# A change to a kernel

A Trainium2 kernel in Tile. Each change is traced through the code before it is run; then its result is given, and at the end why.

## The kernel

This version passes the check below.

~~~python
from contextlib import ExitStack
import concourse.bass as bass
import concourse.tile as tile
from concourse import mybir
from concourse.masks import make_block_diagonal, make_identity
from concourse._compat import with_exitstack
F32 = mybir.dt.float32
AF = mybir.ActivationFunctionType
ALU = mybir.AluOpType
AX = mybir.AxisListType
PSUM = bass.MemoryType.PSUM
HEADS = 8
EPS = 1e-5
UR = 4
BR = 12
PE_CHUNK = 3
PE_BANDS = (1, 3, 5, 6, 7)
DMA_TAPS = (1, 2)
@with_exitstack
def tile_restormer_block(
    ctx: ExitStack,
    tc: tile.TileContext,
    x: bass.AP,
    ln1_w: bass.AP,
    ln1_b: bass.AP,
    wq: bass.AP,
    wk: bass.AP,
    wv: bass.AP,
    wp: bass.AP,
    ln2_w: bass.AP,
    ln2_b: bass.AP,
    w_in: bass.AP,
    w_dw: bass.AP,
    w_out: bass.AP,
    out: bass.AP,
):
    nc = tc.nc
    B, C, H, W = x.shape
    P = 128
    HID = w_in.shape[0]
    NCH = HID // P
    NB, NU, UPB = H // BR, H // UR, BR // UR
    UT = UR * W
    TPU = UT // P
    NTOK = H * W
    HP, WP = H + 2, W + 2
    D = C // HEADS
    assert C == P and UT % P == 0 and H % BR == 0 and NCH == 4
    xv = x.rearrange("b c h w -> b c (h w)")
    ov = out.rearrange("b c h w -> b c (h w)")
    const = ctx.enter_context(tc.tile_pool(name="const", bufs=1))
    xpool = ctx.enter_context(tc.tile_pool(name="xpool", bufs=6))
    x1pool = ctx.enter_context(tc.tile_pool(name="x1pool", bufs=3))
    p_tr = ctx.enter_context(tc.tile_pool(name="p_tr", bufs=3, space=PSUM))
    p_h = ctx.enter_context(tc.tile_pool(name="p_h", bufs=2, space=PSUM))
    p_o = ctx.enter_context(tc.tile_pool(name="p_o", bufs=2, space=PSUM))
    p_g = ctx.enter_context(tc.tile_pool(name="p_g", bufs=1, space=PSUM))
    xbs, x1s = {}, {}
    def load_band(i, b):
        t = x1pool.tile([P, BR * W], F32, tag="x1", name=f"x1_{i}_{b}")
        nc.sync.dma_start(out=t, in_=xv[i, :, b * BR * W : (b + 1) * BR * W])
        x1s[i, b] = t
    def load_residual(i, b):
        t = xpool.tile([P, BR * W], F32, tag="xb", name=f"xb_{i}_{b}")
        nc.sync.dma_start(out=t, in_=xv[i, :, b * BR * W : (b + 1) * BR * W])
        xbs[i, b] = t
    ident = const.tile([P, P], F32, name="ident")
    make_identity(nc, ident)
    blocks = const.tile([P, P], F32, name="blocks")
    make_block_diagonal(nc, blocks, D)
    ones = const.tile([P, 1], F32, name="ones")
    nc.gpsimd.memset(ones, 1.0)
    mhalf = const.tile([P, 4], F32, name="mhalf")
    nc.gpsimd.memset(mhalf, -0.5)
    def column(v, name):
        t = const.tile([P, 1], F32, name=name)
        nc.scalar.dma_start(out=t, in_=v.rearrange("(c o) -> c o", o=1))
        return t
    w1, b1 = column(ln1_w, "w1"), column(ln1_b, "b1")
    w2, b2 = column(ln2_w, "w2"), column(ln2_b, "b2")
    wv_sb = const.tile([P, P], F32, name="wv_sb")
    nc.scalar.dma_start(out=wv_sb, in_=wv)
    dw = const.tile([P, NCH, 9], F32, name="dw")
    nc.scalar.dma_start(out=dw, in_=w_dw.rearrange("(n p) o kh kw -> p n (o kh kw)", p=P))
    wqkT = const.tile([P, 2 * P], F32, name="wqkT")
    cqk = const.tile([1, 2 * P], F32, name="cqk")
    wpT = const.tile([P, P], F32, name="wpT")
    winT = const.tile([P, NCH, P], F32, name="winT")
    woutT = const.tile([P, NCH, P], F32, name="woutT")
    comp = const.tile([P, 9, P], F32, name="comp")
    for b in range(2):
        load_band(0, b)
    with tc.tile_pool(name="setup", bufs=1) as sp, tc.tile_pool(name="setup2", bufs=2) as sp2:
        wqk_sb = sp.tile([P, 2, P], F32, name="wqk_sb")
        nc.scalar.dma_start(out=wqk_sb[:, 0, :], in_=wq)
        nc.scalar.dma_start(out=wqk_sb[:, 1, :], in_=wk)
        wp_sb = sp.tile([P, P], F32, name="wp_sb")
        nc.scalar.dma_start(out=wp_sb, in_=wp)
        win_sb = sp.tile([P, NCH, P], F32, name="win_sb")
        nc.scalar.dma_start(out=win_sb, in_=w_in.rearrange("(n p) c kh kw -> p n (c kh kw)", p=P))
        wout_sb = sp.tile([P, HID], F32, name="wout_sb")
        nc.scalar.dma_start(out=wout_sb, in_=w_out.rearrange("c j kh kw -> c (j kh kw)"))
        def transposed(dst, src):
            pt = p_tr.tile([P, P], F32, tag="tr", name="pt")
            nc.tensor.transpose(pt, src, ident)
            nc.vector.tensor_copy(dst, pt)
        wqkT0 = sp.tile([P, 2 * P], F32, name="wqkT0")
        for z in range(2):
            transposed(wqkT0[:, z * P : (z + 1) * P], wqk_sb[:, z, :])
        nc.vector.tensor_scalar(wqkT, wqkT0, w1, None, ALU.mult)
        pc = p_tr.tile([1, 2 * P], F32, tag="tr", name="pc")
        nc.tensor.matmul(pc, lhsT=b1, rhs=wqkT0, start=True, stop=True)
        nc.vector.tensor_copy(cqk, pc)
        transposed(wpT, wp_sb)
        for n in range(NCH):
            transposed(winT[:, n, :], win_sb[:, n, :])
            transposed(woutT[:, n, :], wout_sb[:, n * P : (n + 1) * P])
        for t in range(9):
            wt = sp2.tile([P, P], F32, tag="wt", name="wt")
            nc.vector.tensor_scalar(
                wt, win_sb[:, PE_CHUNK, :], dw[:, PE_CHUNK, t : t + 1], None, ALU.mult
            )
            transposed(comp[:, t, :], wt)
    pad = ctx.enter_context(tc.tile_pool(name="pad", bufs=1))
    xns = [pad.tile([P, HP, WP], F32, tag=f"xn{k}", name=f"xn{k}") for k in range(min(B, 2))]
    for xn in xns:
        nc.gpsimd.memset(xn[:, 0, :], 0.0)
        nc.gpsimd.memset(xn[:, HP - 1, :], 0.0)
        nc.gpsimd.memset(xn[:, 1 : HP - 1, 0:1], 0.0)
        nc.gpsimd.memset(xn[:, 1 : HP - 1, WP - 1 : WP], 0.0)
    small = ctx.enter_context(tc.tile_pool(name="small", bufs=4))
    xhp = ctx.enter_context(tc.tile_pool(name="xhp", bufs=3))
    att = ctx.enter_context(tc.tile_pool(name="att", bufs=1))
    keep = ctx.enter_context(tc.tile_pool(name="keep", bufs=2))
    h1p = ctx.enter_context(tc.tile_pool(name="h1p", bufs=3))
    prp = ctx.enter_context(tc.tile_pool(name="prp", bufs=3))
    h3p = ctx.enter_context(tc.tile_pool(name="h3p", bufs=2 * NCH))
    def interior(i, u):
        return xns[i % 2][:, 1 + u * UR : 1 + (u + 1) * UR, 1 : 1 + W]
    def rows(t):
        return t.rearrange("p (r w) -> p r w", w=W)
    def x_unit(i, u, of=xbs):
        b, s = divmod(u, UPB)
        return of[i, b][:, s * UT : (s + 1) * UT]
    def normalised(xt, name):
        pT = p_tr.tile([P, TPU, P], F32, tag="tr", name=f"pT_{name}")
        for j in range(TPU):
            nc.tensor.transpose(pT[:, j, :], xt[:, j * P : (j + 1) * P], ident)
        st = small.tile([P, TPU, 6], F32, tag="st", name=f"st_{name}")
        mv = small.tile([P, TPU, 2], F32, tag="mv", name=f"mv_{name}")
        for j in range(TPU):
            nc.vector.bn_stats(st[:, j, :], pT[:, j, :])
            nc.vector.bn_aggr(mv[:, j, :], st[:, j, :])
        ve = small.tile([P, TPU], F32, tag="ve", name=f"ve_{name}")
        nc.vector.tensor_scalar(ve, mv[:, :, 1], EPS, None, ALU.add)
        rstd = small.tile([P, TPU], F32, tag="rstd", name=f"rstd_{name}")
        nc.gpsimd.tensor_tensor(rstd, ve, mhalf[:, :TPU], ALU.pow)
        nb = small.tile([P, TPU], F32, tag="nb", name=f"nb_{name}")
        nc.vector.scalar_tensor_tensor(nb, mv[:, :, 0], -1.0, rstd, ALU.mult, ALU.mult)
        zT = xhp.tile([P, TPU, P], F32, tag="zT", name=f"zT_{name}")
        for j in range(TPU):
            nc.scalar.activation(
                zT[:, j, :], pT[:, j, :], AF.Identity,
                bias=nb[:, j : j + 1], scale=rstd[:, j : j + 1],
            )
        pB = p_tr.tile([P, UT], F32, tag="tr", name=f"pB_{name}")
        for j in range(TPU):
            nc.tensor.transpose(pB[:, j * P : (j + 1) * P], zT[:, j, :], ident)
        return zT, pB
    grams, sums, mats = {}, {}, {}
    def ln1_unit(i, u):
        if u == 0:
            grams[i] = p_g.tile([P, P], F32, tag="g", name=f"g_{i}")
            sums[i] = keep.tile([P, NU], F32, tag="sums", name=f"sums_{i}")
        zT, pB = normalised(x_unit(i, u, x1s), f"a{i}_{u}")
        for j in range(TPU):
            nc.tensor.matmul(
                grams[i], lhsT=zT[:, j, :], rhs=zT[:, j, :],
                start=(u == 0 and j == 0), stop=(u == NU - 1 and j == TPU - 1),
            )
        nc.scalar.activation(
            interior(i, u), rows(pB), AF.Identity, accum_out=sums[i][:, u : u + 1]
        )
    def attention(i):
        places = dict(gsb="ma", kq="ma", em="ma", y="ma", e="mb", a="mb", mT="mb")
        def sb(shape, tag, pool=att):
            return pool.tile(shape, F32, tag=places.get(tag, tag), name=f"{tag}_{i}")
        def ps(shape, tag):
            return p_tr.tile(shape, F32, tag="tr", name=f"{tag}_{i}")
        s = sb([P, 1], "s")
        nc.vector.tensor_reduce(s, sums[i], AX.X, ALU.add)
        g = sb([P, P], "gsb")
        nc.vector.tensor_copy(g, grams[i])
        ps_s = ps([1, P], "ps_s")
        nc.tensor.matmul(ps_s, lhsT=s, rhs=ident, start=True, stop=True)
        srow = sb([1, P], "srow")
        nc.vector.tensor_copy(srow, ps_s)
        ps_u = ps([P, 2 * P], "ps_u")
        nc.tensor.matmul(ps_u, lhsT=g, rhs=wqkT, start=True, stop=False)
        nc.tensor.matmul(ps_u, lhsT=srow, rhs=cqk, start=False, stop=True)
        u = sb([P, 2 * P], "u")
        nc.vector.tensor_copy(u, ps_u)
        ps_r = ps([1, 2 * P], "ps_r")
        nc.tensor.matmul(ps_r, lhsT=s, rhs=wqkT, start=True, stop=True)
        srqk = sb([1, 2 * P], "srqk")
        nc.vector.scalar_tensor_tensor(srqk, cqk, float(NTOK), ps_r, ALU.mult, ALU.add)
        prod = sb([P, 2 * P], "prod")
        nc.vector.tensor_mul(prod, u, wqkT)
        prow = sb([1, 2 * P], "prow")
        nc.vector.tensor_mul(prow, srqk, cqk)
        ps_n = ps([P, 2], "ps_n")
        for z in range(2):
            zs = slice(z * P, (z + 1) * P)
            nc.tensor.matmul(ps_n[:, z : z + 1], lhsT=prod[:, zs], rhs=ones, start=True, stop=False)
            nc.tensor.matmul(
                ps_n[:, z : z + 1], lhsT=prow[:, zs], rhs=ones[0:1, :], start=False, stop=True
            )
        n2 = sb([P, 2], "n2")
        nc.vector.tensor_scalar(n2, ps_n, 1e-24, None, ALU.max)
        rn = sb([P, 2], "rn")
        nc.gpsimd.tensor_tensor(rn, n2, mhalf[:, :2], ALU.pow)
        rq = sb([P, 1], "rq")
        nc.vector.tensor_scalar(rq, rn[:, 0:1], float(D) ** -0.5, None, ALU.mult)
        ps_kq = ps([P, P], "ps_kq")
        nc.tensor.matmul(ps_kq, lhsT=u[:, P:], rhs=wqkT[:, :P], start=True, stop=False)
        nc.tensor.matmul(ps_kq, lhsT=srqk[:, P:], rhs=cqk[:, :P], start=False, stop=True)
        kq = sb([P, P], "kq")
        nc.vector.tensor_scalar(kq, ps_kq, rn[:, 1:2], None, ALU.mult)
        ps_qk = ps([P, P], "ps_qk")
        nc.tensor.transpose(ps_qk, kq, ident)
        e = sb([P, P], "e")
        nc.scalar.activation(e, ps_qk, AF.Exp, scale=rq)
        em = sb([P, P], "em")
        nc.vector.tensor_mul(em, e, blocks)
        den = sb([P, 1], "den")
        nc.vector.tensor_reduce(den, em, AX.X, ALU.add)
        rden = sb([P, 1], "rden")
        nc.vector.reciprocal(rden, den)
        a = sb([P, P], "a")
        nc.vector.tensor_scalar(a, em, rden, None, ALU.mult)
        ps_y = ps([P, P], "ps_y")
        nc.tensor.matmul(ps_y, lhsT=a, rhs=wpT, start=True, stop=True)
        y = sb([P, P], "y")
        nc.vector.tensor_copy(y, ps_y)
        ps_m = ps([P, P], "ps_m")
        nc.tensor.matmul(ps_m, lhsT=wv_sb, rhs=y, start=True, stop=True)
        mT = sb([P, P], "mT")
        nc.vector.tensor_copy(mT, ps_m)
        mwT = sb([P, P], "mwT", keep)
        nc.vector.tensor_scalar(mwT, ps_m, w1, None, ALU.mult)
        ps_d = ps([P, 1], "ps_d")
        nc.tensor.matmul(ps_d, lhsT=mT, rhs=b1, start=True, stop=True)
        d = sb([P, 1], "d", keep)
        nc.vector.tensor_copy(d, ps_d)
        mats[i] = mwT, d
    def ln2_unit(i, u):
        mwT, d = mats[i]
        pm = p_h.tile([P, UT], F32, tag="h", name=f"pm_{i}_{u}")
        nc.tensor.matmul(rows(pm), lhsT=mwT, rhs=interior(i, u), start=True, stop=True)
        xt = x_unit(i, u)
        nc.vector.scalar_tensor_tensor(xt, pm, d, xt, ALU.add, ALU.add)
        _, pB = normalised(xt, f"b{i}_{u}")
        nc.scalar.activation(interior(i, u), rows(pB), AF.Identity, bias=b2, scale=w2)
    def composite(g):
        return g % NB in PE_BANDS
    def prepare(g, n, job):
        i, b = divmod(g, NB)
        xn, r0 = xns[i % 2], b * BR
        h1 = job["h1"] = h1p.tile([P, BR + 2, WP], F32, tag="h1", name=f"h1_{g}_{n}")
        for r in range(0, BR + 2, 5):
            k = min(5, BR + 2 - r)
            ph = p_h.tile([P, k, WP], F32, tag="h", name=f"ph_{g}_{n}_{r}")
            nc.tensor.matmul(
                ph, lhsT=winT[:, n, :], rhs=xn[:, r0 + r : r0 + r + k, :], start=True, stop=True
            )
            nc.scalar.copy(h1[:, r : r + k, :], ph)
        h3 = job["h3"] = h3p.tile([P, BR, W], F32, tag="h3", name=f"h3_{g}_{n}")
        h3s[g, n] = h3
        nc.scalar.activation(h3, h1[:, 0:BR, 0:W], AF.Copy, scale=dw[:, n, 0:1])
    def tap(n, job, t):
        dy, dx = divmod(t, 3)
        nc.vector.scalar_tensor_tensor(
            job["h3"], job["h1"][:, dy : dy + BR, dx : dx + W], dw[:, n, t : t + 1], job["h3"],
            ALU.mult, ALU.add,
        )
    def product(g, n, job, t):
        dy, dx = divmod(t, 3)
        pr = prp.tile([P, BR, W], F32, tag="pr", name=f"pr_{g}_{n}_{t}")
        nc.scalar.activation(
            pr, job["h1"][:, dy : dy + BR, dx : dx + W], AF.Copy, scale=dw[:, n, t : t + 1]
        )
        job.setdefault("pr", []).append(pr)
    def add_products(job):
        for pr in job["pr"][1:]:
            nc.gpsimd.dma_start(out=job["pr"][0], in_=pr, accum_op=ALU.add)
    def add_to_taps(job):
        nc.gpsimd.dma_start(out=job["h3"], in_=job["pr"][0], accum_op=ALU.add)
    def gelu(job):
        nc.scalar.activation(job["h3"], job["h3"], AF.Gelu)
    h3s = {}
    def by_matmuls(g, s):
        i, b = divmod(g, NB)
        xn = xns[i % 2]
        if s == 0:
            h3s[g, PE_CHUNK] = h3p.tile([P, BR, W], F32, tag="h3", name=f"h3_{g}_{PE_CHUNK}")
        h3 = h3s[g, PE_CHUNK]
        pc = p_h.tile([P, UR, W], F32, tag="h", name=f"pc_{g}_{s}")
        for t in range(9):
            dy, dx = divmod(t, 3)
            r = b * BR + s * UR + dy
            nc.tensor.matmul(
                pc, lhsT=comp[:, t, :], rhs=xn[:, r : r + UR, dx : dx + W],
                start=(t == 0), stop=(t == 8),
            )
        nc.scalar.activation(h3[:, s * UR : (s + 1) * UR, :], pc, AF.Gelu)
    def ffn_out(g, s):
        i, b = divmod(g, NB)
        po = p_o.tile([P, UT], F32, tag="o", name=f"po_{g}_{s}")
        for n in range(NCH):
            nc.tensor.matmul(
                rows(po), lhsT=woutT[:, n, :], rhs=h3s[g, n][:, s * UR : (s + 1) * UR, :],
                start=(n == 0), stop=(n == NCH - 1),
            )
        xt = x_unit(i, s + b * UPB)
        nc.vector.tensor_add(xt, po, xt)
        if s == UPB - 1:
            nc.sync.dma_start(out=ov[i, :, b * BR * W : (b + 1) * BR * W], in_=xbs[i, b])
    NG = B * NB
    jobs, first = [], []
    for g in range(NG):
        first.append(len(jobs))
        jobs += [(g, n) for n in range(NCH) if not (composite(g) and n == PE_CHUNK)]
    first += [len(jobs), len(jobs) + 3]
    for g in range(3):
        first.append(first[-1] + 3)
    places = []
    def at(when, work):
        places.append((when, len(places), work))
    def spread(start, end, works):
        for k, w in enumerate(works):
            at(start + (end - start) * k / len(works), w)
    taps_left = [t for t in range(1, 9) if t not in DMA_TAPS]
    for j, (g, n) in enumerate(jobs):
        job = {}
        at(j - 1, lambda g=g, n=n, job=job: prepare(g, n, job))
        for k, t in enumerate(taps_left):
            at(j + k / len(taps_left), lambda n=n, job=job, t=t: tap(n, job, t))
        for k, t in enumerate(DMA_TAPS):
            at(j + 0.4 * k, lambda g=g, n=n, job=job, t=t: product(g, n, job, t))
        at(j + 0.9, lambda job=job: add_products(job))
        at(j + 1.1, lambda job=job: add_to_taps(job))
        at(j + 1.9, lambda job=job: gelu(job))
    for g in range(NG):
        start, end = first[g], first[g + 1]
        if composite(g):
            spread(start, end, [lambda g=g, s=s: by_matmuls(g, s) for s in range(UPB)])
        spread(end + 1.2, end + 4.2, [lambda g=g, s=s: ffn_out(g, s) for s in range(UPB)])
        i, b = divmod(g, NB)
        if g >= 2:
            due = first[g - 1] - 1.7
            early = first[g - 2] - 1.7
            at(early - 3, lambda i=i, b=b: load_residual(i, b))
            units = range(b * UPB, (b + 1) * UPB)
            spread(early, due, [lambda i=i, u=u: ln2_unit(i, u) for u in units])
        if b == 0 and i + 1 < B:
            begin, done = first[g] - 0.5, first[g + 6] - 4.7
            for u in range(NU):
                when = begin + (done - begin) * u / NU
                if u % UPB == 0:
                    at(when - 2, lambda i=i, u=u: load_band(i + 1, u // UPB))
                at(when, lambda i=i, u=u: ln1_unit(i + 1, u))
            at(done, lambda i=i: attention(i + 1))
    for u in range(NU):
        if u % UPB == 0 and u // UPB + 2 < NB:
            load_band(0, u // UPB + 2)
        ln1_unit(0, u)
    attention(0)
    load_residual(0, 0)
    load_residual(0, 1)
    for u in range(2 * UPB):
        ln2_unit(0, u)
    for _, _, work in sorted(places, key=lambda p: p[:2]):
        work()
_INS = ['x', 'L0_conv_ln1_w', 'L0_conv_ln1_b', 'L0_conv_wq', 'L0_conv_wk', 'L0_conv_wv', 'L0_conv_wp',
        'L0_conv_ln2_w', 'L0_conv_ln2_b', 'L0_conv_w_in', 'L0_conv_w_dw', 'L0_conv_w_out']
def kernel(**inputs):
    import numpy as _np
    import concourse.bacc as _bacc
    import concourse.tile as _tile
    from concourse import mybir as _mybir
    from concourse.bass_utils import run_bass_kernel_spmd as _run
    nc = _bacc.Bacc("TRN2", target_bir_lowering=False, num_devices=1)
    arrays, args = {}, []
    for name in _INS:
        a = _np.ascontiguousarray(inputs[name])
        arrays[f"in_{name}_dram"] = a
        args.append(nc.dram_tensor(f"in_{name}_dram", a.shape, _mybir.dt.from_np(a.dtype), kind="ExternalInput").ap())
    args.append(nc.dram_tensor("out_0_dram", inputs["x"].shape, _mybir.dt.float32, kind="ExternalOutput").ap())
    with _tile.TileContext(nc) as tc:
        tile_restormer_block(tc, *args)
    r = _run(nc, [arrays], core_ids=[0])
    return r.results[0]["out_0_dram"]
~~~

## The check

Each version is built for the chip and then run in the instruction-level simulator with its race detector on. The run must end, and the outputs must be finite and agree with the reference within bounds. A version can fail by a data race, a semaphore race, a deadlock, NaN or inf, wrong values, a read of memory that it has not written, or a refusal by the build. The simulator fills memory that was never written with NaN and refuses most reads of bytes that still belong to an earlier tile. Tile gives a tile its slot at its first write; tiles of one tag take their slots in the order in which the code first writes them, while other ready work may be reordered; a deadlock over slots is found when the kernel is built.

## Change 1, to the kernel above

~~~diff
--- before.py
+++ after.py
@@ -16,6 +16,9 @@
 PE_CHUNK = 3
 PE_BANDS = (1, 3, 5, 6, 7)
 DMA_TAPS = (1, 2)
+BU = 2
+ATT = 2.2
+LEAD = 3.0
 @with_exitstack
 def tile_restormer_block(
     ctx: ExitStack,
@@ -52,8 +55,9 @@
     xpool = ctx.enter_context(tc.tile_pool(name="xpool", bufs=6))
     x1pool = ctx.enter_context(tc.tile_pool(name="x1pool", bufs=3))
     p_tr = ctx.enter_context(tc.tile_pool(name="p_tr", bufs=3, space=PSUM))
+    p_b = ctx.enter_context(tc.tile_pool(name="p_b", bufs=1, space=PSUM))
     p_h = ctx.enter_context(tc.tile_pool(name="p_h", bufs=2, space=PSUM))
-    p_o = ctx.enter_context(tc.tile_pool(name="p_o", bufs=2, space=PSUM))
+    p_o = ctx.enter_context(tc.tile_pool(name="p_o", bufs=1, space=PSUM))
     p_g = ctx.enter_context(tc.tile_pool(name="p_g", bufs=1, space=PSUM))
     xbs, x1s = {}, {}
     def load_band(i, b):
@@ -70,7 +74,7 @@
     make_block_diagonal(nc, blocks, D)
     ones = const.tile([P, 1], F32, name="ones")
     nc.gpsimd.memset(ones, 1.0)
-    mhalf = const.tile([P, 4], F32, name="mhalf")
+    mhalf = const.tile([P, BU * TPU], F32, name="mhalf")
     nc.gpsimd.memset(mhalf, -0.5)
     def column(v, name):
         t = const.tile([P, 1], F32, name=name)
@@ -88,8 +92,6 @@
     winT = const.tile([P, NCH, P], F32, name="winT")
     woutT = const.tile([P, NCH, P], F32, name="woutT")
     comp = const.tile([P, 9, P], F32, name="comp")
-    for b in range(2):
-        load_band(0, b)
     with tc.tile_pool(name="setup", bufs=1) as sp, tc.tile_pool(name="setup2", bufs=2) as sp2:
         wqk_sb = sp.tile([P, 2, P], F32, name="wqk_sb")
         nc.scalar.dma_start(out=wqk_sb[:, 0, :], in_=wq)
@@ -139,165 +141,241 @@
         return xns[i % 2][:, 1 + u * UR : 1 + (u + 1) * UR, 1 : 1 + W]
     def rows(t):
         return t.rearrange("p (r w) -> p r w", w=W)
-    def x_unit(i, u, of=xbs):
+    def x_unit(i, u, of):
         b, s = divmod(u, UPB)
         return of[i, b][:, s * UT : (s + 1) * UT]
-    def normalised(xt, name):
-        pT = p_tr.tile([P, TPU, P], F32, tag="tr", name=f"pT_{name}")
-        for j in range(TPU):
-            nc.tensor.transpose(pT[:, j, :], xt[:, j * P : (j + 1) * P], ident)
-        st = small.tile([P, TPU, 6], F32, tag="st", name=f"st_{name}")
-        mv = small.tile([P, TPU, 2], F32, tag="mv", name=f"mv_{name}")
-        for j in range(TPU):
-            nc.vector.bn_stats(st[:, j, :], pT[:, j, :])
-            nc.vector.bn_aggr(mv[:, j, :], st[:, j, :])
-        ve = small.tile([P, TPU], F32, tag="ve", name=f"ve_{name}")
-        nc.vector.tensor_scalar(ve, mv[:, :, 1], EPS, None, ALU.add)
-        rstd = small.tile([P, TPU], F32, tag="rstd", name=f"rstd_{name}")
-        nc.gpsimd.tensor_tensor(rstd, ve, mhalf[:, :TPU], ALU.pow)
-        nb = small.tile([P, TPU], F32, tag="nb", name=f"nb_{name}")
-        nc.vector.scalar_tensor_tensor(nb, mv[:, :, 0], -1.0, rstd, ALU.mult, ALU.mult)
-        zT = xhp.tile([P, TPU, P], F32, tag="zT", name=f"zT_{name}")
-        for j in range(TPU):
-            nc.scalar.activation(
-                zT[:, j, :], pT[:, j, :], AF.Identity,
-                bias=nb[:, j : j + 1], scale=rstd[:, j : j + 1],
-            )
-        pB = p_tr.tile([P, UT], F32, tag="tr", name=f"pB_{name}")
-        for j in range(TPU):
-            nc.tensor.transpose(pB[:, j * P : (j + 1) * P], zT[:, j, :], ident)
-        return zT, pB
     grams, sums, mats = {}, {}, {}
-    def ln1_unit(i, u):
-        if u == 0:
-            grams[i] = p_g.tile([P, P], F32, tag="g", name=f"g_{i}")
-            sums[i] = keep.tile([P, NU], F32, tag="sums", name=f"sums_{i}")
-        zT, pB = normalised(x_unit(i, u, x1s), f"a{i}_{u}")
-        for j in range(TPU):
-            nc.tensor.matmul(
-                grams[i], lhsT=zT[:, j, :], rhs=zT[:, j, :],
-                start=(u == 0 and j == 0), stop=(u == NU - 1 and j == TPU - 1),
-            )
-        nc.scalar.activation(
-            interior(i, u), rows(pB), AF.Identity, accum_out=sums[i][:, u : u + 1]
-        )
-    def attention(i):
-        places = dict(gsb="ma", kq="ma", em="ma", y="ma", e="mb", a="mb", mT="mb")
+    places = []
+    def at(when, work):
+        places.append((when, len(places), work))
+    def spread(start, end, works):
+        for k, w in enumerate(works):
+            at(start + (end - start) * k / len(works), w)
+    def norm_batch(s, i, k, second):
+        us = range(k * BU, (k + 1) * BU)
+        name = f"{'b' if second else 'a'}{i}_{k}"
+        of = xbs if second else x1s
+        d = {}
+        def begin():
+            d["st"] = small.tile([P, BU * TPU, 6], F32, tag="st", name=f"st_{name}")
+        def mix(u):
+            mwT, bias = mats[i]
+            pm = p_h.tile([P, UT], F32, tag="h", name=f"pm_{i}_{u}")
+            nc.tensor.matmul(rows(pm), lhsT=mwT, rhs=interior(i, u), start=True, stop=True)
+            d["pm", u] = pm, bias
+        def residual(u):
+            pm, bias = d.pop(("pm", u))
+            xt = x_unit(i, u, of)
+            nc.vector.scalar_tensor_tensor(xt, pm, bias, xt, ALU.add, ALU.add)
+        def forth(u):
+            pT = d["pT", u] = p_tr.tile([P, TPU, P], F32, tag="tr", name=f"pT_{name}_{u}")
+            xt = x_unit(i, u, of)
+            for j in range(TPU):
+                nc.tensor.transpose(pT[:, j, :], xt[:, j * P : (j + 1) * P], ident)
+        def stats(u):
+            for j in range(TPU):
+                nc.vector.bn_stats(d["st"][:, (u - us[0]) * TPU + j, :], d["pT", u][:, j, :])
+        def moments():
+            st, n = d["st"], BU * TPU
+            m2 = d["m2"] = small.tile([P, n], F32, tag="m2", name=f"m2_{name}")
+            dm = small.tile([P, n], F32, tag="dm", name=f"dm_{name}")
+            q = small.tile([P, n], F32, tag="q", name=f"q_{name}")
+            ve = d["ve"] = small.tile([P, n], F32, tag="ve", name=f"ve_{name}")
+            nc.vector.tensor_tensor(dm, st[:, :, 1], st[:, :, 4], ALU.subtract)
+            nc.vector.scalar_tensor_tensor(
+                q, st[:, :, 2], C * EPS, st[:, :, 5], ALU.add, ALU.add
+            )
+            nc.vector.tensor_tensor(m2, st[:, :, 1], st[:, :, 4], ALU.add)
+            nc.vector.scalar_tensor_tensor(dm, dm, 0.25, dm, ALU.mult, ALU.mult)
+            nc.vector.scalar_tensor_tensor(ve, q, 1.0 / C, dm, ALU.mult, ALU.add)
+        def power():
+            n = BU * TPU
+            rstd = d["rstd"] = small.tile([P, n], F32, tag="rstd", name=f"rstd_{name}")
+            nc.gpsimd.tensor_tensor(rstd, d["ve"], mhalf[:, :n], ALU.pow)
+        def shift():
+            n = BU * TPU
+            nb = d["nb"] = small.tile([P, n], F32, tag="nb", name=f"nb_{name}")
+            nc.vector.scalar_tensor_tensor(nb, d["m2"], -0.5, d["rstd"], ALU.mult, ALU.mult)
+        def scaled(u):
+            zT = d["zT", u] = xhp.tile([P, TPU, P], F32, tag="zT", name=f"zT_{name}_{u}")
+            pT = d.pop(("pT", u))
+            for j in range(TPU):
+                c = (u - us[0]) * TPU + j
+                nc.scalar.activation(
+                    zT[:, j, :], pT[:, j, :], AF.Identity,
+                    bias=d["nb"][:, c : c + 1], scale=d["rstd"][:, c : c + 1],
+                )
+        def back(u):
+            zT = d["zT", u]
+            pB = d["pB", u] = p_b.tile([P, UT], F32, tag="b", name=f"pB_{name}_{u}")
+            for j in range(TPU):
+                nc.tensor.transpose(pB[:, j * P : (j + 1) * P], zT[:, j, :], ident)
+        def gram(u):
+            if u == 0:
+                grams[i] = p_g.tile([P, 4 * P], F32, tag="g", name=f"g_{i}")
+            zT = d["zT", u]
+            for j in range(TPU):
+                nc.tensor.matmul(
+                    grams[i][:, :P], lhsT=zT[:, j, :], rhs=zT[:, j, :],
+                    start=(u == 0 and j == 0), stop=(u == NU - 1 and j == TPU - 1),
+                )
+        def place(u):
+            pB = d.pop(("pB", u))
+            if second:
+                nc.scalar.activation(interior(i, u), rows(pB), AF.Identity, bias=b2, scale=w2)
+            else:
+                if u == 0:
+                    sums[i] = keep.tile([P, NU], F32, tag="sums", name=f"sums_{i}")
+                nc.scalar.activation(
+                    interior(i, u), rows(pB), AF.Identity, accum_out=sums[i][:, u : u + 1]
+                )
+        at(s - 0.3, begin)
+        for m, u in enumerate(us):
+            t = s + 0.25 * m
+            if second:
+                at(t - 0.4, lambda u=u: mix(u))
+                at(t - 0.2, lambda u=u: residual(u))
+            at(t, lambda u=u: forth(u))
+            at(t + 0.15, lambda u=u: stats(u))
+        t = s + 0.25 * BU
+        at(t, moments)
+        at(t + 0.02, power)
+        at(t + 0.36, shift)
+        for m, u in enumerate(us):
+            at(t + 0.4 + 0.15 * m, lambda u=u: scaled(u))
+            at(t + 0.5 + 0.15 * m, lambda u=u: back(u))
+            at(t + 0.6 + 0.15 * m, lambda u=u: place(u))
+            if not second:
+                at(t + 0.55 + 0.15 * m, lambda u=u: gram(u))
+    def attention(s, i):
+        places_of = dict(gsb="ma", kq="ma", em="ma", y="ma", e="mb", a="mb", mT="mb")
+        steps = []
+        v = {}
         def sb(shape, tag, pool=att):
-            return pool.tile(shape, F32, tag=places.get(tag, tag), name=f"{tag}_{i}")
+            v[tag] = pool.tile(shape, F32, tag=places_of.get(tag, tag), name=f"{tag}_{i}")
+            return v[tag]
+        columns = dict(ps_s=128, ps_u=256, ps_r=0, ps_n=128, ps_kq=256, ps_qk=384, ps_y=0, ps_m=128, ps_d=256)
         def ps(shape, tag):
-            return p_tr.tile(shape, F32, tag="tr", name=f"{tag}_{i}")
-        s = sb([P, 1], "s")
-        nc.vector.tensor_reduce(s, sums[i], AX.X, ALU.add)
-        g = sb([P, P], "gsb")
-        nc.vector.tensor_copy(g, grams[i])
-        ps_s = ps([1, P], "ps_s")
-        nc.tensor.matmul(ps_s, lhsT=s, rhs=ident, start=True, stop=True)
-        srow = sb([1, P], "srow")
-        nc.vector.tensor_copy(srow, ps_s)
-        ps_u = ps([P, 2 * P], "ps_u")
-        nc.tensor.matmul(ps_u, lhsT=g, rhs=wqkT, start=True, stop=False)
-        nc.tensor.matmul(ps_u, lhsT=srow, rhs=cqk, start=False, stop=True)
-        u = sb([P, 2 * P], "u")
-        nc.vector.tensor_copy(u, ps_u)
-        ps_r = ps([1, 2 * P], "ps_r")
-        nc.tensor.matmul(ps_r, lhsT=s, rhs=wqkT, start=True, stop=True)
-        srqk = sb([1, 2 * P], "srqk")
-        nc.vector.scalar_tensor_tensor(srqk, cqk, float(NTOK), ps_r, ALU.mult, ALU.add)
-        prod = sb([P, 2 * P], "prod")
-        nc.vector.tensor_mul(prod, u, wqkT)
-        prow = sb([1, 2 * P], "prow")
-        nc.vector.tensor_mul(prow, srqk, cqk)
-        ps_n = ps([P, 2], "ps_n")
-        for z in range(2):
-            zs = slice(z * P, (z + 1) * P)
-            nc.tensor.matmul(ps_n[:, z : z + 1], lhsT=prod[:, zs], rhs=ones, start=True, stop=False)
-            nc.tensor.matmul(
-                ps_n[:, z : z + 1], lhsT=prow[:, zs], rhs=ones[0:1, :], start=False, stop=True
-            )
-        n2 = sb([P, 2], "n2")
-        nc.vector.tensor_scalar(n2, ps_n, 1e-24, None, ALU.max)
-        rn = sb([P, 2], "rn")
-        nc.gpsimd.tensor_tensor(rn, n2, mhalf[:, :2], ALU.pow)
-        rq = sb([P, 1], "rq")
-        nc.vector.tensor_scalar(rq, rn[:, 0:1], float(D) ** -0.5, None, ALU.mult)
-        ps_kq = ps([P, P], "ps_kq")
-        nc.tensor.matmul(ps_kq, lhsT=u[:, P:], rhs=wqkT[:, :P], start=True, stop=False)
-        nc.tensor.matmul(ps_kq, lhsT=srqk[:, P:], rhs=cqk[:, :P], start=False, stop=True)
-        kq = sb([P, P], "kq")
-        nc.vector.tensor_scalar(kq, ps_kq, rn[:, 1:2], None, ALU.mult)
-        ps_qk = ps([P, P], "ps_qk")
-        nc.tensor.transpose(ps_qk, kq, ident)
-        e = sb([P, P], "e")
-        nc.scalar.activation(e, ps_qk, AF.Exp, scale=rq)
-        em = sb([P, P], "em")
-        nc.vector.tensor_mul(em, e, blocks)
-        den = sb([P, 1], "den")
-        nc.vector.tensor_reduce(den, em, AX.X, ALU.add)
-        rden = sb([P, 1], "rden")
-        nc.vector.reciprocal(rden, den)
-        a = sb([P, P], "a")
-        nc.vector.tensor_scalar(a, em, rden, None, ALU.mult)
-        ps_y = ps([P, P], "ps_y")
-        nc.tensor.matmul(ps_y, lhsT=a, rhs=wpT, start=True, stop=True)
-        y = sb([P, P], "y")
-        nc.vector.tensor_copy(y, ps_y)
-        ps_m = ps([P, P], "ps_m")
-        nc.tensor.matmul(ps_m, lhsT=wv_sb, rhs=y, start=True, stop=True)
-        mT = sb([P, P], "mT")
-        nc.vector.tensor_copy(mT, ps_m)
-        mwT = sb([P, P], "mwT", keep)
-        nc.vector.tensor_scalar(mwT, ps_m, w1, None, ALU.mult)
-        ps_d = ps([P, 1], "ps_d")
-        nc.tensor.matmul(ps_d, lhsT=mT, rhs=b1, start=True, stop=True)
-        d = sb([P, 1], "d", keep)
-        nc.vector.tensor_copy(d, ps_d)
-        mats[i] = mwT, d
-    def ln2_unit(i, u):
-        mwT, d = mats[i]
-        pm = p_h.tile([P, UT], F32, tag="h", name=f"pm_{i}_{u}")
-        nc.tensor.matmul(rows(pm), lhsT=mwT, rhs=interior(i, u), start=True, stop=True)
-        xt = x_unit(i, u)
-        nc.vector.scalar_tensor_tensor(xt, pm, d, xt, ALU.add, ALU.add)
-        _, pB = normalised(xt, f"b{i}_{u}")
-        nc.scalar.activation(interior(i, u), rows(pB), AF.Identity, bias=b2, scale=w2)
+            c = columns[tag]
+            v[tag] = grams[i][: shape[0], c : c + shape[1]]
+            return v[tag]
+        def step(f):
+            steps.append(f)
+        @step
+        def _():
+            nc.vector.tensor_reduce(sb([P, 1], "s"), sums[i], AX.X, ALU.add)
+            nc.vector.tensor_copy(sb([P, P], "gsb"), grams[i][:, :P])
+            nc.tensor.matmul(ps([1, P], "ps_s"), lhsT=v["s"], rhs=ident, start=True, stop=True)
+        @step
+        def _():
+            nc.vector.tensor_copy(sb([1, P], "srow"), v["ps_s"])
+            nc.tensor.matmul(ps([P, 2 * P], "ps_u"), lhsT=v["gsb"], rhs=wqkT, start=True, stop=False)
+            nc.tensor.matmul(v["ps_u"], lhsT=v["srow"], rhs=cqk, start=False, stop=True)
+            nc.tensor.matmul(ps([1, 2 * P], "ps_r"), lhsT=v["s"], rhs=wqkT, start=True, stop=True)
+        @step
+        def _():
+            nc.vector.tensor_copy(sb([P, 2 * P], "u"), v["ps_u"])
+            nc.vector.scalar_tensor_tensor(
+                sb([1, 2 * P], "srqk"), cqk, float(NTOK), v["ps_r"], ALU.mult, ALU.add
+            )
+            nc.vector.tensor_mul(sb([P, 2 * P], "prod"), v["u"], wqkT)
+            nc.vector.tensor_mul(sb([1, 2 * P], "prow"), v["srqk"], cqk)
+            n = ps([P, 2], "ps_n")
+            for z in range(2):
+                zs = slice(z * P, (z + 1) * P)
+                nc.tensor.matmul(n[:, z : z + 1], lhsT=v["prod"][:, zs], rhs=ones, start=True, stop=False)
+                nc.tensor.matmul(
+                    n[:, z : z + 1], lhsT=v["prow"][:, zs], rhs=ones[0:1, :], start=False, stop=True
+                )
+            nc.tensor.matmul(ps([P, P], "ps_kq"), lhsT=v["u"][:, P:], rhs=wqkT[:, :P], start=True, stop=False)
+            nc.tensor.matmul(v["ps_kq"], lhsT=v["srqk"][:, P:], rhs=cqk[:, :P], start=False, stop=True)
+        @step
+        def _():
+            nc.vector.tensor_scalar(sb([P, 2], "n2"), v["ps_n"], 1e-24, None, ALU.max)
+            nc.gpsimd.tensor_tensor(sb([P, 2], "rn"), v["n2"], mhalf[:, :2], ALU.pow)
+        @step
+        def _():
+            pass
+        @step
+        def _():
+            nc.vector.tensor_scalar(sb([P, 1], "rq"), v["rn"][:, 0:1], float(D) ** -0.5, None, ALU.mult)
+            nc.vector.tensor_scalar(sb([P, P], "kq"), v["ps_kq"], v["rn"][:, 1:2], None, ALU.mult)
+            nc.tensor.transpose(ps([P, P], "ps_qk"), v["kq"], ident)
+            nc.scalar.activation(sb([P, P], "e"), v["ps_qk"], AF.Exp, scale=v["rq"])
+        @step
+        def _():
+            em = sb([P, P], "em")
+            nc.vector.tensor_mul(em, v["e"], blocks)
+            nc.vector.tensor_reduce(sb([P, 1], "den"), em, AX.X, ALU.add)
+            nc.vector.reciprocal(sb([P, 1], "rden"), v["den"])
+            nc.vector.tensor_scalar(sb([P, P], "a"), em, v["rden"], None, ALU.mult)
+            nc.tensor.matmul(ps([P, P], "ps_y"), lhsT=v["a"], rhs=wpT, start=True, stop=True)
+        @step
+        def _():
+            nc.vector.tensor_copy(sb([P, P], "y"), v["ps_y"])
+            nc.tensor.matmul(ps([P, P], "ps_m"), lhsT=wv_sb, rhs=v["y"], start=True, stop=True)
+        @step
+        def _():
+            nc.vector.tensor_scalar(sb([P, P], "mwT", keep), v["ps_m"], w1, None, ALU.mult)
+            nc.vector.tensor_copy(sb([P, P], "mT"), v["ps_m"])
+            nc.tensor.matmul(ps([P, 1], "ps_d"), lhsT=v["mT"], rhs=b1, start=True, stop=True)
+        @step
+        def _():
+            nc.vector.tensor_copy(sb([P, 1], "d", keep), v["ps_d"])
+            mats[i] = v["mwT"], v["d"]
+        for k, f in enumerate(steps):
+            at(s + k * ATT / len(steps), f)
     def composite(g):
         return g % NB in PE_BANDS
-    def prepare(g, n, job):
+    h3s = {}
+    def conv_job(j, g, n):
         i, b = divmod(g, NB)
         xn, r0 = xns[i % 2], b * BR
-        h1 = job["h1"] = h1p.tile([P, BR + 2, WP], F32, tag="h1", name=f"h1_{g}_{n}")
-        for r in range(0, BR + 2, 5):
+        d = {}
+        def hidden(r):
+            if r == 0:
+                d["h1"] = h1p.tile([P, BR + 2, WP], F32, tag="h1", name=f"h1_{g}_{n}")
             k = min(5, BR + 2 - r)
-            ph = p_h.tile([P, k, WP], F32, tag="h", name=f"ph_{g}_{n}_{r}")
+            ph = d["ph", r] = p_h.tile([P, k, WP], F32, tag="h", name=f"ph_{g}_{n}_{r}")
             nc.tensor.matmul(
                 ph, lhsT=winT[:, n, :], rhs=xn[:, r0 + r : r0 + r + k, :], start=True, stop=True
             )
-            nc.scalar.copy(h1[:, r : r + k, :], ph)
-        h3 = job["h3"] = h3p.tile([P, BR, W], F32, tag="h3", name=f"h3_{g}_{n}")
-        h3s[g, n] = h3
-        nc.scalar.activation(h3, h1[:, 0:BR, 0:W], AF.Copy, scale=dw[:, n, 0:1])
-    def tap(n, job, t):
-        dy, dx = divmod(t, 3)
-        nc.vector.scalar_tensor_tensor(
-            job["h3"], job["h1"][:, dy : dy + BR, dx : dx + W], dw[:, n, t : t + 1], job["h3"],
-            ALU.mult, ALU.add,
-        )
-    def product(g, n, job, t):
-        dy, dx = divmod(t, 3)
-        pr = prp.tile([P, BR, W], F32, tag="pr", name=f"pr_{g}_{n}_{t}")
-        nc.scalar.activation(
-            pr, job["h1"][:, dy : dy + BR, dx : dx + W], AF.Copy, scale=dw[:, n, t : t + 1]
-        )
-        job.setdefault("pr", []).append(pr)
-    def add_products(job):
-        for pr in job["pr"][1:]:
-            nc.gpsimd.dma_start(out=job["pr"][0], in_=pr, accum_op=ALU.add)
-    def add_to_taps(job):
-        nc.gpsimd.dma_start(out=job["h3"], in_=job["pr"][0], accum_op=ALU.add)
-    def gelu(job):
-        nc.scalar.activation(job["h3"], job["h3"], AF.Gelu)
-    h3s = {}
+        def kept(r):
+            ph = d.pop(("ph", r))
+            nc.scalar.copy(d["h1"][:, r : r + min(5, BR + 2 - r), :], ph)
+        def window(t):
+            dy, dx = divmod(t, 3)
+            return d["h1"][:, dy : dy + BR, dx : dx + W]
+        def first_tap():
+            h3 = h3s[g, n] = h3p.tile([P, BR, W], F32, tag="h3", name=f"h3_{g}_{n}")
+            nc.scalar.activation(h3, window(0), AF.Copy, scale=dw[:, n, 0:1])
+        def product(t):
+            pr = d["pr", t] = prp.tile([P, BR, W], F32, tag="pr", name=f"pr_{g}_{n}_{t}")
+            nc.scalar.activation(pr, window(t), AF.Copy, scale=dw[:, n, t : t + 1])
+        def tap(t):
+            h3 = h3s[g, n]
+            nc.vector.scalar_tensor_tensor(
+                h3, window(t), dw[:, n, t : t + 1], h3, ALU.mult, ALU.add
+            )
+        def sum_products():
+            for t in DMA_TAPS[1:]:
+                nc.gpsimd.dma_start(out=d["pr", DMA_TAPS[0]], in_=d["pr", t], accum_op=ALU.add)
+        def add_products():
+            nc.gpsimd.dma_start(out=h3s[g, n], in_=d["pr", DMA_TAPS[0]], accum_op=ALU.add)
+        def gelu():
+            nc.scalar.activation(h3s[g, n], h3s[g, n], AF.Gelu)
+        for k, r in enumerate(range(0, BR + 2, 5)):
+            at(j - 1.1 + 0.15 * k, lambda r=r: hidden(r))
+            at(j - 1.0 + 0.15 * k, lambda r=r: kept(r))
+        at(j - 0.5, first_tap)
+        for k, t in enumerate(DMA_TAPS):
+            at(j - 0.2 + 0.3 * k, lambda t=t: product(t))
+        left = [t for t in range(1, 9) if t not in DMA_TAPS]
+        for k, t in enumerate(left):
+            at(j + k / len(left), lambda t=t: tap(t))
+        at(j + 0.4, sum_products)
+        at(j + 1.15, add_products)
+        at(j + 1.95, gelu)
     def by_matmuls(g, s):
         i, b = divmod(g, NB)
         xn = xns[i % 2]
@@ -321,8 +399,11 @@
                 rows(po), lhsT=woutT[:, n, :], rhs=h3s[g, n][:, s * UR : (s + 1) * UR, :],
                 start=(n == 0), stop=(n == NCH - 1),
             )
-        xt = x_unit(i, s + b * UPB)
-        nc.vector.tensor_add(xt, po, xt)
+        h3s["po", g, s] = po
+    def add_out(g, s):
+        i, b = divmod(g, NB)
+        xt = x_unit(i, s + b * UPB, xbs)
+        nc.vector.tensor_add(xt, h3s.pop(("po", g, s)), xt)
         if s == UPB - 1:
             nc.sync.dma_start(out=ov[i, :, b * BR * W : (b + 1) * BR * W], in_=xbs[i, b])
     NG = B * NB
@@ -330,57 +411,40 @@
     for g in range(NG):
         first.append(len(jobs))
         jobs += [(g, n) for n in range(NCH) if not (composite(g) and n == PE_CHUNK)]
-    first += [len(jobs), len(jobs) + 3]
-    for g in range(3):
-        first.append(first[-1] + 3)
-    places = []
-    def at(when, work):
-        places.append((when, len(places), work))
-    def spread(start, end, works):
-        for k, w in enumerate(works):
-            at(start + (end - start) * k / len(works), w)
-    taps_left = [t for t in range(1, 9) if t not in DMA_TAPS]
+    first += [len(jobs) + 3 * k for k in range(3)]
+    def job_of(g):
+        if g < 0:
+            return 3.4 * g
+        lo = int(g)
+        return first[lo] + (g - lo) * (first[lo + 1] - first[lo])
     for j, (g, n) in enumerate(jobs):
-        job = {}
-        at(j - 1, lambda g=g, n=n, job=job: prepare(g, n, job))
-        for k, t in enumerate(taps_left):
-            at(j + k / len(taps_left), lambda n=n, job=job, t=t: tap(n, job, t))
-        for k, t in enumerate(DMA_TAPS):
-            at(j + 0.4 * k, lambda g=g, n=n, job=job, t=t: product(g, n, job, t))
-        at(j + 0.9, lambda job=job: add_products(job))
-        at(j + 1.1, lambda job=job: add_to_taps(job))
-        at(j + 1.9, lambda job=job: gelu(job))
+        conv_job(j, g, n)
     for g in range(NG):
         start, end = first[g], first[g + 1]
         if composite(g):
-            spread(start, end, [lambda g=g, s=s: by_matmuls(g, s) for s in range(UPB)])
-        spread(end + 1.2, end + 4.2, [lambda g=g, s=s: ffn_out(g, s) for s in range(UPB)])
-        i, b = divmod(g, NB)
-        if g >= 2:
-            due = first[g - 1] - 1.7
-            early = first[g - 2] - 1.7
-            at(early - 3, lambda i=i, b=b: load_residual(i, b))
-            units = range(b * UPB, (b + 1) * UPB)
-            spread(early, due, [lambda i=i, u=u: ln2_unit(i, u) for u in units])
-        if b == 0 and i + 1 < B:
-            begin, done = first[g] - 0.5, first[g + 6] - 4.7
-            for u in range(NU):
-                when = begin + (done - begin) * u / NU
-                if u % UPB == 0:
-                    at(when - 2, lambda i=i, u=u: load_band(i + 1, u // UPB))
-                at(when, lambda i=i, u=u: ln1_unit(i + 1, u))
-            at(done, lambda i=i: attention(i + 1))
-    for u in range(NU):
-        if u % UPB == 0 and u // UPB + 2 < NB:
-            load_band(0, u // UPB + 2)
-        ln1_unit(0, u)
-    attention(0)
-    load_residual(0, 0)
-    load_residual(0, 1)
-    for u in range(2 * UPB):
-        ln2_unit(0, u)
-    for _, _, work in sorted(places, key=lambda p: p[:2]):
-        work()
+            spread(start + 0.5, end + 0.5, [lambda g=g, s=s: by_matmuls(g, s) for s in range(UPB)])
+        for s in range(UPB):
+            at(end + 1.3 + 0.8 * s, lambda g=g, s=s: ffn_out(g, s))
+            at(end + 1.7 + 0.8 * s, lambda g=g, s=s: add_out(g, s))
+    for i in range(B):
+        begin2 = job_of(NB * i - 1) - LEAD
+        due1 = begin2 - ATT - 1.6
+        begin1 = job_of(NB * (i - 1)) - 1.0 if i else due1 - 8
+        loaded = set()
+        for k in range(NU // BU):
+            s1 = begin1 + (due1 - begin1) * k / (NU // BU)
+            s2 = job_of(NB * i + (BU * k - UPB) / UPB) - LEAD
+            for of, load, s in ((1, load_band, s1), (2, load_residual, s2)):
+                for u in range(k * BU, (k + 1) * BU):
+                    if (of, u // UPB) not in loaded:
+                        loaded.add((of, u // UPB))
+                        at(s - 2, lambda load=load, i=i, b=u // UPB: load(i, b))
+            norm_batch(s1, i, k, False)
+            norm_batch(s2, i, k, True)
+        attention(due1 + 1.2, i)
+    with tc.manual_schedule():
+        for _, _, work in sorted(places, key=lambda p: p[:2]):
+            work()
 _INS = ['x', 'L0_conv_ln1_w', 'L0_conv_ln1_b', 'L0_conv_wq', 'L0_conv_wk', 'L0_conv_wv', 'L0_conv_wp',
         'L0_conv_ln2_w', 'L0_conv_ln2_b', 'L0_conv_w_in', 'L0_conv_w_dw', 'L0_conv_w_out']
 def kernel(**inputs):
~~~

### Trace

1. Hunks in order.
 - Constants `BU`, `ATT`, `LEAD` are added.
 - A PSUM pool `p_b` (bufs=1) is added and `p_o` drops from 2 to 1. `p_tr` stays at 3, with tag "tr" now used only by `pT`.
 - `mhalf` becomes `[P, BU * TPU]`.
 - The two early `load_band` calls go.
 - `normalised`, `ln1_unit` and `ln2_unit` become `norm_batch`, timed pieces over two units, with new `small` tags `m2`, `dm`, `q`.
 - `attention` becomes ten timed steps whose PSUM views are columns of `grams[i]`, now `[P, 4 * P]`.
 - `conv_job` splits the hidden convolution into pieces.
 - `add_out` is split from `ffn_out`.
 - The time table is rebuilt, and all work is issued inside `tc.manual_schedule()`.

2. Sizes. `x.shape` is not printed. `PE_BANDS` reaches 7, which fits NB = 8, H = 96. `5 * WP <= 512` and `UT % P == 0` fit W = 96. Then UT = 384, TPU = 3, UPB = 3, NU = 24 and there are 12 batches per image. `keep` and `xns` for two images point to B of at least 2, though no line fixes B.

3. Do the PSUM banks fit? 3 + 1 + 2 + 1 + 1 = 8, and each tile is at most 2 KiB per partition (`4 * P` fp32 is exactly 2048 bytes). The Trainium skill's PSUM page gives 8 banks, so space is met exactly.

4. Does attention inside the gram's bank lose partial sums? That PSUM page says a first matmul clears the written-bits of its whole bank, not the data. The gram ends at `stop=(u == NU - 1 and j == TPU - 1)` and `gsb` is copied before `ps_u`. `ps_u` (columns 256–511) issues its two matmuls back to back, and `ps_r` starts after them. Each `ps_n` column finishes its pair before the next starts, and `ps_kq` follows as a pair. `ps_n` lands on `ps_r`'s columns after `srqk` has read them, and `ps_kq` on `ps_u`'s after the copy to `u`. No open group is cleared.

5. Are the moments right? The code treats `st[:, :, 1]` and `[.., 4]` as the two half means and `[.., 2]`, `[.., 5]` as their summed squares. With that layout, `ve = (M2a + M2b + C*EPS)/C + dm*dm/4` and `nb = -(ma + mb)/2 * rstd` match mean and variance of 128 channels. The Trainium skill does not state the `bn_stats` layout, so only consistency is checked here. The tiles are SBUF, so GpSimd's `pow` is legal. `mhalf[:, :2]` and `[:, :6]` are inside 6 columns.

6. Times of the conv jobs. Jobs per band are 4, 3, 4, 3, 4, 3, 3, 3, so `first` = 0, 4, 7, 11, 14, 18, 21, 24, 27. Image 0's LN1 starts at -18.2 and steps 8/12 = 0.667. Its LN2 starts at -6.4, -4.13, -1.67, 1.0, 3.0, 5.333, 8.0 and so on.

7. How long does a `pT` live? `forth` runs at s and s + 0.25. The last reads, `scaled`, run at s + 0.9 and s + 1.05. In image 0's LN1 the third tile comes at s + 0.667 and the fourth at s + 0.917, after the release at s + 0.9. Three slots are enough for that stream alone.

8. What when image 1's LN1 runs beside image 0's LN2? For i = 1: `begin2` = 24 - 3 = 21, `due1` = 17.2, `begin1` = -1, step 18.2/12 = 1.517. LN1 batches start at -1, 0.517, 2.033, 3.55, 5.067, 6.583. First meeting: LN2 at -1.667 and LN1 at -1. The fourth tile is at -0.75 and the first release at -0.767, so that one fits by a hair. Next: LN1 at 0.517 and LN2 at 1.0. The fourth `pT` is written at 1.25, while the first is read until 1.417. Four tiles are live in issue order over three slots.

9. Does that overlap already block, or only stall? PE would wait at the fourth `forth` for ACT's `scaled` at 1.417. That needs `shift` on VectorE at 1.377, ahead of the fourth tile's `stats` at 1.40. No engine queue closes a cycle, so a builder that merely inserts waits gets through here. The printed lines do not show whether `manual_schedule` accepts a slot request before the releasing read is issued.

10. Is there a tighter meeting? LN1 of image 1, batch 4 (units 8, 9), has s = 5.067. LN2 of image 0, batch 5 (units 10, 11), has s = 5.333. Issue order is:
 - PE: `forth` A0 5.067, A1 5.317, B0 5.333, B1 5.583.
 - VectorE: `moments` A 5.567, `stats` B1 5.733, `shift` A 5.927.
 - ACT: `scaled` A0 5.967.
 The three slots hold A0, A1 and B0. B1 needs one of them.

11. Can any of those three be released first? A0 and A1 need `d["nb"]` from `shift` A. `shift` A stands behind `stats` B1 in VectorE's queue, and the PSUM page calls that queue strict FIFO. `stats` B1 reads `d["pT", u]` of B1, which PE has not written. B0 is released by `scaled` of B, which needs `moments` over both B0 and B1. Earlier tiles cannot help, as all three slots are taken. So PE waits for ACT, ACT for VectorE, and VectorE for PE. That is a closed cycle with the written order kept.

12. Could the scheduler step around it? Ordinary scheduling might issue `shift` A before `stats` B1. The work is now issued under `with tc.manual_schedule():` from a sorted list, which by its name and the hand-made times holds that order. Its body is not printed.

13. Does the fault depend on B >= 2? For B = 1 the LN1/LN2 meetings vanish. Checking another tag, `h3` has 8 slots. Group 0 has four tiles and group 1 has three plus `by_matmuls`, which makes 8. Job 7's `first_tap` writes the ninth at 6.5. Group 0's last reader is `ffn_out(0, 2)` at 4 + 1.3 + 1.6 = 6.9. That is nine live in issue order. PE's work up to 6.9 needs nothing ACT issues after 6.5, so it is a stall if waits may point forward, and a slot deadlock if they may not.

14. Remaining places. `pr`: job j's pair is last read at j + 1.15 and j + 0.4, and the next job's second `pr` is at j + 1.1. That makes three live, which fits. `h1` is complete by j - 0.7, before `first_tap` at j - 0.5. `mats[0]` is set at about -7.0, before the first `mix` at -6.8. `po` with one slot: `add_out` at +1.7 precedes the next `ffn_out` at +2.1.

15. Weighing. Values, banks and first writers hold up. The slot count of tag "tr" does not: the meeting at 5.067 and 5.333 closes a cycle whatever way waits are inserted, if issue order is kept and there are two images. The `h3` overlap adds a second route to the same class. The forecast is a deadlock over slots, found at build. The doubt left is the unseen body of `manual_schedule` and the unprinted B.

Verdict before the run: it deadlocks (chance of passing: 14 in 100).

### Result

The version deadlocked.

~~~text
DeadlockException: Deadlock detected!
Tile pT_b0_5_11_1653 (needed by I-1654, InstMatmult from kernel.py::174) is waiting for a slot of tag 'tr' of pool 'p_tr' (bufs=3); all of that tag's slots are held by pT_a1_4_8_1590, pT_a1_4_9_1613, pT_b0_5_10_1618.
If the tiles on a line above must be live at the same time, raise bufs= for their tag or give some of them another tag.
  line 463, in kernel: with _tile.TileContext(nc) as tc:
~~~

## Trying a fix

Steps 10 and 11 found it: `pT_b0_5_11` needs a fourth `tr` slot while `pT_a1_4_8`, `pT_a1_4_9` and `pT_b0_5_10` hold bufs=3. Pooling `p_b`'s bank supplies it. Step 13's `h3` wait also closes a cycle, at 13.5, through `scaled` 13.55, `back` 13.65 and `ffn_out` 13.9.

~~~diff
--- before.py
+++ after.py
@@ -55,6 +55,5 @@
     xpool = ctx.enter_context(tc.tile_pool(name="xpool", bufs=6))
     x1pool = ctx.enter_context(tc.tile_pool(name="x1pool", bufs=3))
-    p_tr = ctx.enter_context(tc.tile_pool(name="p_tr", bufs=3, space=PSUM))
-    p_b = ctx.enter_context(tc.tile_pool(name="p_b", bufs=1, space=PSUM))
+    p_tr = ctx.enter_context(tc.tile_pool(name="p_tr", bufs=4, space=PSUM))
     p_h = ctx.enter_context(tc.tile_pool(name="p_h", bufs=2, space=PSUM))
     p_o = ctx.enter_context(tc.tile_pool(name="p_o", bufs=1, space=PSUM))
@@ -208,5 +207,5 @@
         def back(u):
             zT = d["zT", u]
-            pB = d["pB", u] = p_b.tile([P, UT], F32, tag="b", name=f"pB_{name}_{u}")
+            pB = d["pB", u] = p_tr.tile([P, UT], F32, tag="tr", name=f"pB_{name}_{u}")
             for j in range(TPU):
                 nc.tensor.transpose(pB[:, j * P : (j + 1) * P], zT[:, j, :], ident)
@@ -425,6 +424,6 @@
             spread(start + 0.5, end + 0.5, [lambda g=g, s=s: by_matmuls(g, s) for s in range(UPB)])
         for s in range(UPB):
-            at(end + 1.3 + 0.8 * s, lambda g=g, s=s: ffn_out(g, s))
-            at(end + 1.7 + 0.8 * s, lambda g=g, s=s: add_out(g, s))
+            at(end + 1.3 + 0.5 * s, lambda g=g, s=s: ffn_out(g, s))
+            at(end + 1.7 + 0.5 * s, lambda g=g, s=s: add_out(g, s))
     for i in range(B):
         begin2 = job_of(NB * i - 1) - LEAD
~~~

Each overlapping LN1 or LN2 batch holds at most two `tr` tiles, `pB` included, because `scaled` frees one before each `back`; image 0's LN1 alone peaks at four. Banks stay 4 + 2 + 1 + 1 = 8. The last `ffn_out` moves to end + 2.3, before the next `h3` at end + 2.5, and `po` still alternates within one slot. SBUF is unchanged but near its limit, and later errors may have been hidden. Chance of passing: 80 in 100.

The patched version passed the check.

The run confirms that the three edits together pass, though not on a chip. The patch cures the fault for the check and keeps the paired batches and their overlap. It gives up `p_b`'s separate bank and the 0.8 spacing of `ffn_out` and `add_out`. No run tested the retiming alone, so the `h3` cycle at 13.5 rests on the recounted time table.

## Why change 1 failed

The deciding rule comes from the engines' in-order queues: a wait for a slot may point forward in a fixed issue order, unless, for every holder of a slot, the releasing instruction or something it depends on, by data or by its place in a queue, stands behind the waiting instruction itself or behind work that needs the waiting tile. Here `scaled` of A releases, and the `shift` it needs stands behind `stats` of B1. Before the change, the code of `normalised` wrote one unit's `nb` and its activations into `zT` before the next unit's `bn_stats`, and there was no `tc.manual_schedule()`.

The time table implies the same rule for `h3`, though no run reported it: an ACT instruction that waits for a slot must not stand ahead of ACT work that PE needs before its releasing `ffn_out`.

On a chip. The build stops while the instructions are being ordered, so no program exists and nothing reaches a chip.

The trace in hindsight. The forecast was right. Steps 10 and 11 decided it. One detail is false: step 1 says that tag "tr" is now used only by `pT`, but the setup still takes `pt` (in `transposed`) and `pc` from `p_tr` with that tag. Those tiles belong to the setup and are not among the holders in the message, so the forecast does not change.

Step 12 rested on the unseen body of `manual_schedule`; the stop fits the written order being kept. Steps 2 and 13 left B and H unprinted: the names `a1` and `b0` settle at least two images, and units 8 to 11 fit the assumed batches. The earlier meeting of step 9 was not reported, which fits its reading as a wait without a cycle.

Step 13's second route, nine `h3` tiles over eight slots, was not reported. Its account of the place at 6.5 as a stall fits the printed times, but it did not look at the later place at 13.5, where `scaled` and `back` fall between. The patched version moves the last `ffn_out` ahead of that ninth tile; whether the overlap would stop the build alone was not run.

To carry over. When hand-timed pieces under a manual schedule share a slot tag, merge the streams by time and count the live tiles; if a new tile finds all slots held, check at every such meeting whether at least one holder can be released. A holder cannot be if its releasing instruction, or anything which that instruction depends on, stands behind the new tile's own reader, or behind the waiting instruction itself, on an in-order engine.
